# A change to a kernel

A Trainium2 kernel in raw Bass. Each change is traced through the code before it is run; then its result is given, and at the end why.

## The inputs

From the reference program:

~~~python
kernel_name = 'mk_gnn_ffn_d2_gnn_r16_6b0e25'
~~~

The reference program's inputs, by name, type and shape:

~~~text
x: float32 [1250, 768]
src: int32 [40000]
dst: int32 [40000]
L0_gnn_W1s: float32 [768, 768]
L0_gnn_b1s: float32 [768]
L0_gnn_W1d: float32 [768, 768]
L0_gnn_b1d: float32 [768]
L0_gnn_attn1: float32 [8, 96]
L0_gnn_ln1_w: float32 [768]
L0_gnn_ln1_b: float32 [768]
L0_gnn_Wos: float32 [768, 768]
L0_gnn_bos: float32 [768]
L0_gnn_Wod: float32 [768, 768]
L0_gnn_bod: float32 [768]
L0_gnn_attno: float32 [1, 768]
L0_gnn_lno_w: float32 [768]
L0_gnn_lno_b: float32 [768]
L0_ffn_phi: float32 [768, 32, 32]
L0_ffn_scale: float32 [1]
L0_ffn_w1: float32 [32, 768, 192]
L0_ffn_b1: float32 [32, 192]
L0_ffn_w2: float32 [32, 192, 768]
L0_ffn_b2: float32 [32, 768]
L1_gnn_W1: float32 [768, 768]
L1_gnn_b1: float32 [768]
L1_gnn_W2: float32 [768, 768]
L1_gnn_b2: float32 [768]
L1_ffn_router_w: float32 [768, 8]
L1_ffn_router_b: float32 [8]
L1_ffn_w1: float32 [8, 768, 1152]
L1_ffn_b1: float32 [8, 1152]
L1_ffn_w2: float32 [8, 1152, 768]
L1_ffn_b2: float32 [8, 768]
~~~

## The kernel

This version passes the check below. Parts that the changes do not touch are left out, as marked.

~~~python
from contextlib import ExitStack
import concourse.bass as bass
from concourse import mybir
ALU = mybir.AluOpType
ACT = mybir.ActivationFunctionType
AX = mybir.AxisListType
F32 = mybir.dt.float32
I32 = mybir.dt.int32
U32 = mybir.dt.uint32
FR = mybir.dt.float32r
F16, BF16 = mybir.dt.float16, mybir.dt.bfloat16
U16 = mybir.dt.uint16
P = 128
NODES, D = 1250, 768
NB = -(-NODES // P)
ROWS = NB * P
LAST = NODES - (NB - 1) * P
KD = D // P
EDGES = 40000
WIDE, NARROW = 4, P // 4
WIDE_GROUPS = -(-EDGES // (P * WIDE))
WIDE_BLOCKS = -(-NODES // NARROW)
WIDE_VISITS = WIDE_GROUPS + WIDE_BLOCKS - 1
# ... lines 24 to 33 stand in the diff
assert VQ <= P
PAIR_VISITS = -(-EDGES // (2 * P)) + NB - 1
PAIR_RING = 8
# ... lines 37 to 41 left out
HEADS = 8
BANK = 512
ds = bass.ds
# ... lines 45 to 49 left out
class Chain:
    def __init__(self, eng, sem):
        self.eng, self.sem, self.base, self.i, self.per, self.n = eng, sem, 0, None, 0, 0
# ... lines 53 to 59 left out
    def __call__(self, ins):
        ins.then_inc(self.sem, 1)
        self.n += 1
        at = self.base + self.n
        self.eng.wait_ge(self.sem, at if self.i is None else self.i * self.per + at)
        return ins
class Scope(ExitStack):
# ... lines 67 to 74 left out
    def sb(self, name, shape, dt=F32):
        return self.enter_context(self.nc.sbuf_tensor(f"{self.name}_{name}", shape, dt))
    def ps(self, name, shape):
        return self.enter_context(self.nc.psum_tensor(f"{self.name}_{name}", shape, F32))
    def sem(self, name):
        self.sems.append(self.nc.alloc_semaphore(f"{self.name}_{name}"))
        return self.sems[-1]
def head_width(heads):
    he = D // heads + 3
# ... lines 84 to 88 left out
def layer_norms(nc, dve, chain, H, X, W, weight=None, bias=None, row=None, dealt=False, scale=None, st=None):
# ... lines 90 to 96 left out
        last = nc.vector.bn_aggr(W.mv[:, b, :], st[:, b])
# ... lines 98 to 110 left out
    for b in range(NB):
        to, at = H[:, b, :], X[:, b, 0:D]
        if dealt:
            to, at = to.rearrange("p (k q) -> p k q", k=KD), at.rearrange("p (q k) -> p k q", k=KD)
        last = nc.vector.tensor_scalar(to, at, W.mv[:, b, 0:1], W.rstd[:, b:b + 1], ALU.subtract, ALU.mult)
# ... lines 116 to 126 left out
def inverse_roots(nc, dve, chain, W, val, root, out):
    W.n += 1
    dve.sem_inc(W.s_val, 1)
# ... lines 130 to 135 left out
def square_roots(nc, act, W, val, root):
    W.m += 1
    act.wait_ge(W.s_val, W.m)
# ... lines 139 to 145 stand in the diff
        tile_no, unit = c.sb("tile_no", [TQ, 4], I32), c.sb("unit", [TQ, 4], I32)
        tile_nof, unitf = c.sb("tile_nof", [TQ, 4]), c.sb("unitf", [TQ, 4])
        rest, restf = c.sb("rest", [TQ, 4], I32), c.sb("restf", [TQ, 4])
        start = c.sb("start", [TQ, 3, 4])
        steps = c.sb("steps", [P, NEAR_LIST])
        visit_no = c.sb("visit_no", [VQ, VN])
        before = [c.sb(f"before{n}", [TQ, 4, visits], BF16) for n, (_, _, visits) in enumerate(LISTS)]
        ones, onesb = c.sb("ones", [P, P]), c.sb("onesb", [P, P], BF16)
        near_hot, pair_hot = c.sb("near_hot", [TQ, 4, NEAR_LIST]), c.sb("pair_hot", [TQ, 4, PAIR_VISITS, 2])
# ... lines 155 to 159 left out
        blocks = c.sb("blocks", [1, NEAR_VISITS])
# ... lines 161 to 165 left out
        near_u, pair_u = psU[:, 0:NEAR_LIST], psU[:, NEAR_LIST:NEAR_LIST + PAIR_VISITS]
# ... lines 167 to 172 left out
        s_gi, s_id, s_iota, s_cast, s_v = (c.sem(n) for n in ("gi", "ident", "iota", "cast", "v"))
        s_before, s_units, s_hot, s_lists, s_local = (c.sem(n) for n in ("before", "units", "hot", "listed", "local"))
# ... lines 175 to 177 left out
        def _(sp):
            sp.wait_ge(s_zero, 2)
            for j, e, s_e in ((1, dst, s_dst), (0, src, s_src)):
# ... lines 181 to 183 left out
                sp.dma_start(rows[whole:whole + 1, j, 3, 0:full - whole * P], e[3 * TQ * P + whole * P:EDGES].rearrange("(t p) -> t p", t=1)).then_inc(s_e, 16)
            sp.wait_ge(s_zero, 3)
            sp.dma_start(R.X[:, 0:NB - 1, :], x[0:(NB - 1) * P, :].rearrange("(b p) d -> p b d", p=P)).then_inc(s_x, 16)
            sp.dma_start(R.X[0:LAST, NB - 1, :], x[(NB - 1) * P:NODES, :]).then_inc(s_x, 16)
# ... lines 188 to 196 left out
        def _(pool):
# ... lines 198 to 200 left out
            nc.gpsimd.iota(steps[:], [[1, NEAR_LIST]], 0, 0, **lax).then_inc(s_iota, 1)
            nc.gpsimd.iota(visit_no[:], [[VQ, VN]], 0, 1, **lax).then_inc(s_iota, 1)
            nc.gpsimd.iota(R.minus_near[:], [[1, 1]], 0, -1, **lax).then_inc(s_iota, 1)
# ... lines 204 to 208 left out
        def _(dve):
# ... lines 210 to 217 left out
            nc.vector.memset(R.X[:, NB - 1, :], 0.0).then_inc(s_zero, 1)
            dve.wait_ge(s_gi, 1)
# ... lines 220 to 226 stand in the diff
                nc.vector.tensor_single_scalar(unit[:], firsts, bits, ALU.arith_shift_right)
                chain(nc.vector.tensor_single_scalar(rest[:], tile_no[:], tiles - 1, ALU.bitwise_and))
# ... lines 229 to 233 left out
                for q in range(4):
                    last = nc.vector.tensor_scalar(before[n][:, q, :], steps[0:TQ, 0:visits], start[:, n, q:q + 1], None, ALU.is_ge)
# ... lines 236 to 256 left out
                nc.vector.tensor_scalar(R.turn[:, q], pair_tile[0:VQ].rearrange("p v k -> p (v k)"), near_tile[:, q:q + 1], None, ALU.is_equal)
            chain(nc.vector.tensor_tensor(shift[:], near_tile[:], visit_no[:], ALU.subtract))
# ... lines 259 to 264 stand in the diff
            chain(nc.vector.tensor_scalar(down[:], down[:], float(P), None, ALU.mult))
            dve.wait_ge(s_x, 32)
# ... lines 267 to 271 left out
            dve.sem_inc(s_local, 1)
# ... lines 273 to 275 left out
            own = R.ends[:, 0, :, 1:P + 1]
# ... lines 277 to 330 left out
GATHERED = 8
# ... lines 332 to 339 left out
def first_spread(nc, act, R, s_one, s_away, s_spread):
    act.wait_ge(s_one, 1)
    act.wait_ge(R.s_dsts[0], 16)
    nc.scalar.activation(R.away[:, 0], R.dsts[:, 0, :], ACT.Abs, bias=R.minus_near[:]).then_inc(s_away, 1)
    act.wait_ge(s_away, 1)
    nc.scalar.activation(R.spread[:, 0].rearrange("p k e -> p (k e)"), R.away[:, 0], ACT.Relu, scale=-1.0, bias=R.one[:]).then_inc(s_spread, 1)
def project(nc, R, name, weights, table, biases, attn, heads):
    hd, he = D // heads, head_width(heads)
    width = heads * he
    with Scope(nc, name) as c:
        w = [c.sb("w0", [P, KD, D]), R.X[:, 0:KD, :]]
        bias = [c.sb(f"bias{j}", [P, D]) for j in range(2)]
        spare = R.L[:].rearrange("p h n -> p (h n)")
# ... lines 353 to 364 stand in the diff
        def _(sp):
            for j in range(2):
# ... lines 367 to 373 left out
            for s in range(2):
                sp.dma_start(R.dsts[:, s, :], R.near_rows[s * 4:s * 4 + 4, :].rearrange("k p -> (k p)").partition_broadcast(P)).then_inc(R.s_dsts[s], 16)
# ... lines 376 to 393 stand in the diff
                for s in range(2):
                    b = i * 2 + s
                    act.wait_ge(s_turn, b + 1)
                    nc.scalar.copy(rows, blk(R.H, b)).then_inc(s_rows, 1)
                    act.wait_ge(s_turn, b + 2)
                    act.wait_ge(s_mm, b * 4 + 4)
                    nc.scalar.copy(rowsT[s][:].rearrange("p (a k) q -> p a (k q)", a=2), psT[s][:, :, 0:HALF]).then_inc(s_turned, 1)
# ... lines 401 to 408 left out
        def _(dve):
            chain = Chain(dve, s_v)
            dve.sem_inc(s_mm, 8)
            dve.sem_inc(s_taken, 4)
            def byhead(t):
                return t.rearrange("p (h e) -> p h e", h=heads)
            outs = byhead(out[:])
            nc.vector.memset(R.one[:], 1.0).then_inc(s_one, 1)
# ... lines 417 to 425 stand in the diff
            nc.vector.memset(scaled[:, :, hd + 1:hd + 2], 1.0)
            nc.vector.memset(scaled[:, :, hd + 2:hd + 3], -1.0)
# ... lines 428 to 443 stand in the diff
                    dve.wait_ge(s_mm, b * 4 + a + 9)
                    o = outs[:, a * hh:(a + 1) * hh, 0:hd] if heads > 1 else outs[:, :, cut]
# ... lines 446 to 452 stand in the diff
                    dve.wait_ge(s_mm, b * 4 + a + 11)
                    nc.vector.tensor_tensor(dest[:, cut], psO[1][:, a, 0:HALF], bias[1][:, cut], ALU.add).then_inc(s_taken, 1)
                    dve.wait_ge(s_taken, b * 4 + 7 + a)
                    own = dest[:, cut].rearrange("p (h e) -> p h e", h=hh)
                    to, rest = high[:, some, 0:hd], low[:, some, 0:hd]
                    chain(nc.vector.tensor_copy(to, own))
# ... lines 459 to 465 stand in the diff
            def turn(b, s):
                pe.wait_ge(s_rows, b + 1)
                pe.wait_ge(s_turned, b + 1)
                for k in range(KD):
                    last = nc.tensor.transpose(psT[s][:, k // 3, (k % 3) * P:(k % 3 + 1) * P], rows[:, k * P:(k + 1) * P], R.ident[:])
# ... lines 471 to 490 left out
def logits_copied(nc, R, name, fs, heads, begun):
    hd, he = D // heads, head_width(heads)
    width = heads * he
    half = width // 2
    RING = GATHERED
    PAIRS = BATCHES // 2
    with Scope(nc, name) as c:
        at, away, one, spread = R.at, R.away, R.one, R.spread
        g, s_g = gathered(R, width), R.s_near
        dsts, s_d = R.dsts, R.s_dsts
        zr = c.sb("zr", [P, 4, width])
        psZ = [c.ps(f"psZ{k}", [P, 2, BANK]) for k in range(4)]
        s_v, s_away, s_spread, s_copied, s_mm, s_part = (c.sem(x) for x in ("v", "away", "spread", "copied", "mm", "part"))
# ... lines 504 to 506 left out
        def _(sp):
            def load(t, s):
                sp.wait_ge(s_away, t + 1)
                sp.dma_start(dsts[:, s, :], R.near_rows[0:NEAR_VISITS].rearrange("(t k) p -> t (k p)", k=4)[ds(t, 1), :].squeeze(0).partition_broadcast(P)).then_inc(s_d[s], 16)
# ... lines 511 to 515 left out
        def _(act):
            act.sem_inc(s_spread, 3)
            act.sem_inc(s_away, 3)
            act.sem_inc(s_mm, 8)
            def distances(t, s, i):
                act.wait_ge(s_d[s], i * 16 + 16)
                act.wait_ge(s_spread, t + 1)
                nc.scalar.activation(away[:, s], dsts[:, s, :], ACT.Abs, bias=R.minus_near[:]).then_inc(s_away, 1)
            def one_hots(t, s):
                act.wait_ge(s_mm, t * 4 + 4)
                act.wait_ge(s_away, t + 3)
                nc.scalar.activation(spread[:, s].rearrange("p k e -> p (k e)"), away[:, s], ACT.Relu, scale=-1.0, bias=one[:]).then_inc(s_spread, 1)
# ... lines 528 to 534 stand in the diff
                    t = i * 2 + s + 1
                    copy(i * 8 + s * 4, s * 4, i)
                    distances(t, 1 - s, i + s)
                    copy(i * 8 + s * 4 + 1, s * 4 + 1, i)
                    copy(i * 8 + s * 4 + 2, s * 4 + 2, i)
                    one_hots(t, 1 - s)
                    copy(i * 8 + s * 4 + 3, s * 4 + 3, i)
            for j in range(4):
                copy(BATCHES * 4 - 4 + j, j, PAIRS)
        @block.gpsimd
# ... lines 545 to 551 stand in the diff
        @block.vector
# ... lines 553 to 559 stand in the diff
                if heads > 1:
                    for h in range(heads):
                        lo, hi = h * he, (h + 1) * he
                        last = nc.vector.scalar_tensor_tensor(out=zr[:, k, lo:hi], in0=psZ[k][:, lo // half, lo % half:lo % half + he], scalar=0.0, in1=at[:, lo:hi],
                                                              op0=ALU.max, op1=ALU.mult, accum_out=R.L[:, h, ds(n, 1)])
                else:
                    last = nc.vector.scalar_tensor_tensor(out=zr[:, k, :].rearrange("p (a e) -> p a e", a=2), in0=psZ[k][:, :, 0:half], scalar=0.0,
                                                          in1=at[:].rearrange("p (a e) -> p a e", a=2), op0=ALU.max, op1=ALU.mult, accum_out=R.L[:, 0, ds(n, 1)])
# ... lines 568 to 571 left out
            for j in range(4):
                reduce(BATCHES * 4 - 4 + j, j)
            dve.wait_ge(s_part, NEAR_VISITS + 4)
        @block.tensor
        def _(pe):
            def visit(n, j, t):
                k = j % 4
                b = pe.value_load(R.near_block[0:1, ds(n, 1)], min_val=0, max_val=NEAR_BLOCKS - 1)
# ... lines 580 to 591 stand in the diff
                    visit(i * 8 + j, j, i * 2 + j // 4)
            for j in range(4):
                visit(BATCHES * 4 - 4 + j, j, BATCHES - 1)
def edge_softmax(nc, R, name, heads, summed, table=None, width=0):
    W = P + 2
    with Scope(nc, name) as c:
        S = c.sb("S", [VQ, VN, heads, W])
# ... lines 599 to 654 left out
        def _(act):
            act.wait_ge(s_same, 1)
            for q in range(VN):
                nc.scalar.copy(pen[:, 1, q, :, 1:P], bcast(same[:, q], 1, heads)).then_inc(s_pen, 1)
            if summed:
                for b in range(NB):
                    nc.scalar.activation(R.sums[:, b].rearrange("p (c i) -> p c i", c=NB), bcast(R.ident[:], 1, NB), ACT.Copy, scale=0.0).then_inc(s_empty, 1)
            for q in range(VN):
                act.wait_ge(s_exp, q + 1)
                nc.scalar.activation(S[:, q, :, 1:P + 1], S[:, q, :, 1:P + 1], ACT.Exp, scale=-1.0).then_inc(s_exped, 1)
            for h in range(heads):
                act.wait_ge(s_ret, h + 1)
                cols = TILES if summed else NEAR_VISITS
                nc.scalar.copy(R.L[:, h, 0:cols], banks[:, h, 0:cols]).then_inc(s_retd, 1)
        @block.gpsimd
        def _(pool):
            if summed:
                nc.gpsimd.iota(numbers[:], [[1, TILES]], 0, 0, allow_small_or_imprecise_dtypes=True).then_inc(s_numbers, 1)
                pool.wait_ge(s_blank, 1)
                for b in range(NB):
                    nc.gpsimd.tensor_copy(R.counts[:, b, b * P:(b + 1) * P], R.ident[:]).then_inc(s_empty, 1)
            else:
                nc.gpsimd.memset(strip[:], 0.0).then_inc(s_strip, 1)
                pool.wait_ge(s_strip, 1)
                nc.gpsimd.tensor_copy(strip[:, ROWS - P:ROWS], R.ident[:]).then_inc(s_strip, 1)
# ... lines 680 to 684 left out
        def _(dve):
# ... lines 686 to 701 left out
            dve.sem_inc(s_same, 1)
# ... lines 703 to 715 left out
            for n in range(max(1, VN * heads // 4)):
                dve.wait_ge(s_turn, n + 1)
                to = S[:, n * 4 // heads, n * 4 % heads:n * 4 % heads + 4, 1:P + 1] if heads > 1 else S[:, :, 0, 1:P + 1]
# ... lines 719 to 727 left out
            dve.sem_inc(s_side, 1)
# ... lines 729 to 749 left out
            dve.sem_inc(s_carry, 1)
# ... lines 751 to 755 left out
            for q in it:
# ... lines 757 to 759 left out
                dve.sem_inc(s_exp, 1)
def aggregate(nc, R, name, table, width, heads):
    cols = width + 1
    cuts = [(0, width // 2), (width // 2, cols)]
    he = width // heads
    RING, DEEP, BANKS, OWN = PAIR_RING, 4, 3, 3
# ... lines 766 to 768 left out
    with Scope(nc, name) as c:
# ... lines 770 to 776 left out
        s_mm, s_sel, s_add = c.sem("mm"), c.sem("sel"), c.sem("add")
        block = c.enter_context(nc.Block())
        @block.gpsimd
        def _(pool):
            nc.gpsimd.memset(R.acc[:, OWN:NB], 0.0).then_inc(s_cleared, 1)
            for n in range(RING, 2 * PAIR_VISITS):
                pool.wait_ge(s_mm, n - RING + 1 + 8)
                nc.gpsimd.indirect_dma_start(
                    out=g[:, n % RING, 0:width], out_offset=None, in_=table,
                    in_offset=bass.IndirectOffsetOnAxis(ap=R.pair_src[:, n:n + 1], axis=0)).then_inc(s_g[n % RING], 16)
        @block.vector
        def _(dve):
            chain = Chain(dve, s_v)
            chain(nc.vector.memset(g[:, :, width:cols], 1.0))
            dve.sem_inc(s_mm, 8)
            dve.sem_inc(s_add, 2 * BANKS)
            dve.sem_inc(s_w[0], 2)
            def make(v, u, i):
                j = u % DEEP
                dve.wait_ge(s_mm, v * 2 + 2)
                nc.vector.tensor_tensor(sel[:, j], bcast(R.nodes[:, 0:P], 1, 2), bcast(R.pair_dst[:, ds(v * 2, 2)], 2, P), ALU.is_equal).then_inc(s_sel, 1)
# ... lines 798 to 800 left out
                nc.vector.tensor_tensor(rows, rows, bcast(weights[u % 2], 2, he), ALU.mult).then_inc(s_w[0], 1)
# ... lines 802 to 819 left out
            dve.wait_ge(s_add, (PAIR_VISITS + BANKS) * 2)
        @block.scalar
        def _(act):
            def show(v, j):
                act.wait_ge(s_w[0], v + 1)
                nc.scalar.copy(weights[j % 2], R.L[:, :, ds(v * 2, 1)].squeeze(2)).then_inc(s_weights, 1)
# ... lines 826 to 856 left out
def edge_sums(nc, R, name, table, rows, x, room):
    UP = 2.0 ** 15
    DEEP = 4
    BATCH = NB // 2
    fetches, by_scalar = (2, 1, 2, 2), (1, 1, 1, 0)
    SCALAR = sum(by_scalar)
    with Scope(nc, name) as c:
# ... lines 864 to 872 left out
        s_v, s_nodes, s_cast, s_minus, s_away, s_eq, s_sel, s_pick, s_mm = (
            c.sem(n) for n in ("v", "nodes", "cast", "minus", "away", "eq", "sel", "pick", "mm"))
        s_part, s_add, s_rows, s_x = c.sem("part"), c.sem("add"), c.sem("rows"), c.sem("x")
# ... lines 876 to 896 left out
        def _(act):
# ... lines 898 to 900 left out
            def make(i, j):
# ... lines 902 to 904 left out
                nc.scalar.activation(away[:], nodes[:], ACT.Abs, bias=minus[:, ds(grp * WIDE, 1)]).then_inc(s_away, 1)
# ... lines 906 to 908 left out
            act.sem_inc(s_pick, 1)
# ... lines 910 to 915 left out
        def _(dve):
# ... lines 917 to 920 left out
            dve.sem_inc(s_cast, 1)
            w = R.L[:, 0, 0:TILES]
            high, low = weight[:, :, 0], weight[:, :, 1]
            chain(nc.vector.tensor_scalar(high, w, UP, None, ALU.mult))
            chain(nc.vector.scalar_tensor_tensor(out=low, in0=w, scalar=UP, in1=high, op0=ALU.mult, op1=ALU.subtract))
            dve.sem_inc(s_mm, DEEP)
            dve.sem_inc(s_add, DEEP)
            groups, blocks = ([dve.alloc_register(f"{name}_{what}{j}") for j in range(DEEP)] for what in ("group", "block"))
# ... lines 929 to 931 left out
            def make(v, j):
# ... lines 933 to 935 left out
                own = sel[:, j, :, 2, :]
                nc.vector.tensor_tensor(own, bcast(nodes[:, ds(own_block * NARROW, NARROW)], 1, WIDE), bcast(R.dst[:, ds(grp * WIDE, WIDE)], 2, NARROW), ALU.is_equal).then_inc(s_eq, 1)
# ... lines 938 to 940 left out
                nc.vector.tensor_tensor(sel[:, j, :, 0:2, :], bcast(own, 2, 2), bcast(weight[:, ds(grp * WIDE, WIDE), :], 3, NARROW), ALU.mult).then_inc(s_sel, 1)
            def add(v, j):
                own_block = dve.snap(blocks[j], min_val=0, max_val=WIDE_BLOCKS - 1)
                sums, counts = (t[:, :, ds(own_block * NARROW, NARROW)].rearrange("p (a b) q -> p a b q", a=2) for t in (R.sums, R.counts))
                high, low, edges = (psC[j][:, :, 0:BATCH * 3 * NARROW].rearrange("p a (b k q) -> p a b k q", b=BATCH, k=3)[:, :, :, k, :] for k in range(3))
                dve.wait_ge(s_mm, v + 1 + DEEP)
                dve.wait_ge(s_add, v + DEEP)
                nc.vector.tensor_tensor(sums, sums, low, ALU.add).then_inc(s_part, 1)
                nc.vector.tensor_tensor(counts, counts, edges, ALU.add)
                dve.wait_ge(s_part, v + 1)
                nc.vector.tensor_tensor(sums, sums, high, ALU.add).then_inc(s_add, 1)
# ... lines 952 to 968 left out
            dve.wait_ge(s_add, WIDE_VISITS + DEEP)
        @block.tensor
        def _(pe):
            def multiply(i, j):
# ... lines 973 to 978 left out
                for b in range(NB):
                    to = psC[j][:, b // BATCH, b % BATCH * 3 * NARROW:(b % BATCH + 1) * 3 * NARROW]
                    for k in range(WIDE):
                        own = pick[j][:, k, b * P:(b + 1) * P] if k < WIDE - n else fetched[j][:, k - WIDE + n, b * P:(b + 1) * P]
# ... lines 983 to 989 left out
def finish_project(nc, R, name, heads, acc, weight, bias, weights, table, biases, attn):
    hd, he = D // heads, head_width(heads)
    width = head_width(1)
    AHEAD = 2
    with Scope(nc, name) as c:
        W = Roots(c)
        spare = R.L[:].rearrange("p h n -> p (h n)")
# ... lines 997 to 1000 left out
        w = [c.sb("w0", [P, KD, D]), R.X[:, 0:KD, :]]
# ... lines 1002 to 1014 stand in the diff
        def _(sp):
# ... lines 1016 to 1024 left out
            for s in range(2):
                sp.dma_start(R.dsts[:, s, :], R.near_rows[s * 4:s * 4 + 4, :].rearrange("k p -> (k p)").partition_broadcast(P)).then_inc(R.s_dsts[s], 16)
# ... lines 1027 to 1039 stand in the diff
            def exponential(b):
                act.wait_ge(s_low, b + 1)
# ... lines 1042 to 1049 left out
            def turned(b):
# ... lines 1051 to 1053 left out
                nc.scalar.copy(rowsT[b % 2][:].rearrange("p (a k) q -> p a (k q)", a=2), psT[b % 2][:, :, 0:HALF]).then_inc(s_turned, 1)
# ... lines 1055 to 1075 left out
        def _(dve):
            chain = Chain(dve, s_v)
# ... lines 1078 to 1086 stand in the diff
            by_head = acc[:, :, 0:heads * he].rearrange("p b (h e) -> p b h e", h=heads)
            chain(nc.vector.tensor_scalar(den[:], by_head[:, :, :, hd:hd + 1], 1e-30, None, ALU.max))
            chain(nc.vector.reciprocal(den[:], den[:]))
            def divide(b):
                nc.vector.tensor_tensor(v[b % 2][:].rearrange("p (h e) -> p h e", h=heads), by_head[:, b, :, 0:hd], den[:, b].broadcast_to([P, heads, hd]), ALU.mult).then_inc(s_low, 1)
            def normalise(b):
                y, at_b = v[b % 2][:], slice(b, b + 1)
                dve.wait_ge(s_exp, b + 1)
                chain(nc.vector.scalar_tensor_tensor(out=y, in0=y, scalar=0.0, in1=e, op0=ALU.max, op1=ALU.add))
                dve.sem_inc(s_done, 1)
# ... lines 1097 to 1102 left out
                dve.sem_inc(s_val, 1)
# ... lines 1104 to 1110 left out
                chain(nc.vector.tensor_tensor(t, t, W.val[:, at_b], ALU.mult))
                chain(nc.vector.tensor_scalar(t, t, -0.5, 1.5, ALU.mult, ALU.add))
# ... lines 1113 to 1123 stand in the diff
                    cut = slice(a * HALF, (a + 1) * HALF)
# ... lines 1125 to 1130 stand in the diff
                    cut = slice(a * HALF, (a + 1) * HALF)
                    dve.wait_ge(s_mm, b * 4 + a + 3)
                    nc.vector.tensor_tensor(dest[:, cut], psO[1][:, a, 0:HALF], plus[1][:, cut], ALU.add).then_inc(s_taken, 1)
                    dve.wait_ge(s_taken, b * 4 + 3 + a)
                    chain(nc.vector.tensor_copy(high[:, cut], dest[:, cut]))
# ... lines 1136 to 1142 stand in the diff
                    nc.vector.memset(R.at[:, D + 2:D + 3], -1.0)
                    if width > D + 3:
# ... lines 1145 to 1195 left out
def mix_soft(nc, R, name, rows, store, phi, weight, bias, scale, disp, comb, normed, ph, squares, sums):
    LAG = 5
    MIXED = ((0, HALF), (HALF, D + 4))
    with Scope(nc, name) as c:
# ... lines 1200 to 1203 left out
        val, root, rstd, part = (c.sb(x, [P, NB]) for x in ("val", "root", "rstd", "part"))
# ... lines 1205 to 1215 left out
        s_rows, s_turn, s_turned, s_mm, s_sub, s_exp = (c.sem(x) for x in ("rows", "turn", "turned", "mm", "sub", "exp"))
# ... lines 1217 to 1235 left out
        def _(act):
# ... lines 1237 to 1255 left out
            def turned(b):
# ... lines 1257 to 1259 left out
                nc.scalar.copy(rowsT[b % 2][:].rearrange("p (a k) q -> p a (k q)", a=2), turned_of[b][:, :, 0:HALF]).then_inc(s_turned, 1)
            def exponentials(b):
                act.wait_ge(s_sub, b + 1)
                nc.scalar.activation(comb[b], logits_of[b][:].rearrange("p a (k q) -> p (a k) q", q=P), ACT.Exp, bias=rm[:, b % 2:b % 2 + 1],
                                     accum_out=sums[:, b:b + 1]).then_inc(s_exp, 1)
# ... lines 1265 to 1289 left out
        def _(dve):
# ... lines 1291 to 1302 left out
            def divisors(b):
# ... lines 1304 to 1308 left out
                dve.sem_inc(s_den, 1)
            def finish(b):
# ... lines 1311 to 1317 left out
                dve.sem_inc(s_val, 1)
# ... lines 1319 to 1436 left out
        s_mm, s_copy = c.sem("mm"), c.sem("copy")
# ... lines 1438 to 1457 left out
def soft_experts(nc, R, name, hidden_weights, b1, w2, b2, slotsT, eo, room, h, comb, spare):
    G, SHARED = EXPERTS // 4, P // 2
    with Scope(nc, name) as c:
# ... lines 1461 to 1485 left out
        def _(act):
# ... lines 1487 to 1490 left out
            for g in range(G):
# ... lines 1492 to 1497 left out
                for odd in range(2):
                    half = slice(odd * SHARED, (odd + 1) * SHARED)
                    for rows, m, n in ((slice(0, P), 0, odd), (half, 1, 2)):
                        to, at = (t.rearrange("p (a b q) -> p a b q", a=2, b=2)[:, :, odd, :] for t in (hT[rows, m, :], psT[rows, n, :]))
# ... lines 1502 to 1586 left out
        s_mm, s_add, s_stats, s_v, s_val, s_root, s_high = (c.sem(x) for x in ("mm", "add", "stats", "v", "val", "root", "high"))
# ... lines 1588 to 1635 left out
def gcn_layers(nc, R, name, layers):
    GROUPS = ((0, 7), (7, 9), (9, 10))
    CHUNKS = ((0, 4), (4, 7), (7, 10))
    STRIP = slice(P - 32, P)
    MANY = 2048.0
    with Scope(nc, name) as c:
# ... lines 1642 to 1656 left out
        s_took, s_copied_rows, s_filled, s_mix, s_turned, s_mm, s_taken, s_out, s_high = (
            c.sem(x) for x in ("took", "copied_rows", "filled", "mix", "turned", "mm", "taken", "out", "high"))
# ... lines 1659 to 1662 left out
        s_last, s_last_root, s_row = c.sem("last"), c.sem("last_root"), c.sem("row")
# ... lines 1664 to 1711 left out
        def _(dve):
# ... lines 1713 to 1783 left out
            for g, (lo, hi) in enumerate(((0, BANK), (BANK, 2 * BANK), (2 * BANK, ROWS))):
                dve.wait_ge(s_took, g + 1)
                own = counts[STRIP, NB - 1, lo:hi]
# ... lines 1787 to 1893 left out
ME, MHID, TOP = 8, 1152, 2
SIDE = P // 2
# ... lines 1896 to 1901 left out
PAIRED = NB * TOP
# ... lines 1903 to 1912 left out
        rows = self.w1[ds(e, 1)].squeeze(0).rearrange("(k p) h -> p k h", p=P)[:, q * n:(q + 1) * n, :]
# ... lines 1914 to 1916 left out
        rows = self.w2[ds(e, 1)].squeeze(0).rearrange("(k p) d -> p k d", p=P)[:, q * n:(q + 1) * n, :]
# ... lines 1918 to 1920 left out
def route(nc, R, name, wr, br, rows_table, out, weights):
    with Scope(nc, name) as c:
        w, bias = c.sb("w", [P, KD, ME]), c.sb("bias", [ME, 1])
        restT, lg = c.sb("restT", [P, KD, ROWS - 2 * BANK]), c.sb("lg", [ME, ROWS])
        cols = [weights.first[1][:, :, 0:BANK], weights.first[1][:, :, BANK:2 * BANK], restT[:]]
# ... lines 1926 to 1932 left out
        blocks, blocksi = c.sb("blocks", [P, ME]), c.sb("blocksi", [P, ME], I32)
# ... lines 1934 to 1950 left out
        s_w, s_v, s_c, s_turn, s_turned, s_mm = (c.sem(x) for x in ("weights", "v", "consts", "turn", "turned", "mm"))
# ... lines 1952 to 1987 left out
        def _(dve):
            chain = Chain(dve, s_v)
            def turned(b):
                dve.wait_ge(s_turn, b + 1)
                to = cols[b // 4][:, :, b % 4 * P:(b % 4 + 1) * P]
# ... lines 1993 to 2077 left out
            for n in range(0, PAIRED, PAIRED // 4):
                part = slice(n, n + PAIRED // 4)
# ... lines 2080 to 2082 left out
            for s in range(2):
                part = slice(s * SIDE, (s + 1) * SIDE)
# ... lines 2085 to 2128 left out
def experts(nc, R, name, rows_table, weights, b2, out):
    THIRD = MHID // PARTS
    with Scope(nc, name) as c:
        w1t, w2t, s_w1, s_w2 = weights.first, weights.second, weights.s_first, weights.s_second
        b1t, s_b1 = weights.bias, weights.s_bias
        rows = [R.H[:, s, :] for s in range(2)]
# ... lines 2135 to 2186 left out
        def _(pool):
# ... lines 2188 to 2195 left out
            for i in range(MP):
                pool.wait_ge(s_scaled, i + 1)
                if i:
                    pool.wait_ge(s_put, 32 * i)
                    pool.sem_inc(s_landed, 1)
                for s in range(2):
                    nc.gpsimd.indirect_dma_start(out=out, out_offset=bass.IndirectOffsetOnAxis(ap=R.slots[:, i, 2 + s:3 + s], axis=0), in_=y[i % 2], in_offset=None,
                                                 bounds_check=NODES - 1, oob_is_err=False, compute_op=ALU.add).then_inc(s_put, 16)
# ... lines 2204 to 2209 left out
        def _(act):
            for i in range(MP):
# ... lines 2212 to 2215 left out
                for q in range(PARTS):
                    act.wait_ge(s_cross, i * PARTS + q + 1)
                    n = KH // PARTS
                    nc.scalar.copy(hT[:, q * n:(q + 1) * n, :].rearrange("p k q -> p (k q)"), psT[:, q, 0:n * P]).then_inc(s_crossed, 1)
# ... lines 2220 to 2301 left out
def program(nc, A, out):
    with ExitStack() as ctx:
        def sb(name, shape, dt=F32):
            return ctx.enter_context(nc.sbuf_tensor(name, shape, dt))
        class R:
            pass
        R.ident = sb("ident", [P, P])
        R.nodes = sb("nodes", [P, P])
        R.X = sb("X", [P, NB, D])
        h_at = -(-nc.sbuf_base // 32) * 32
        R.H = sb("H", [P, NB, D])
        sb("wider", [P, 8 * NB])
        R.dinv = sb("dinv", [P, NB])
        R.st = sb("st", [P, NB, 2, 6])
        R.mv, R.rstd = sb("mv", [P, NB, 2]), sb("rstd", [P, NB])
        R.eye = nc.dram_tensor("eye", (ROWS, ROWS), F16, kind="Internal").ap()
        stored = nc.dram_tensor("stored", (P, NB, ROWS), U16, kind="Internal").ap()
        R.near_rows = nc.dram_tensor("near_rows", (NEAR_LIST, P), BF16, kind="Internal").ap()
        def table(name, width, rows=ROWS):
            return nc.dram_tensor(name, (rows, width), F32, kind="Internal").ap()
        def spreading(n, width):
            room = ExitStack()
            R.at, R.one = room.enter_context(nc.sbuf_tensor(f"attn{n}", [P, width], F32)), room.enter_context(nc.sbuf_tensor(f"one{n}", [P, 1], F32))
            R.away = room.enter_context(nc.sbuf_tensor(f"away{n}", [P, 2, 4 * P], F32))
            R.spread = room.enter_context(nc.sbuf_tensor(f"spread{n}", [P, 2, 4, P], FR))
            return room
        soft = ctx.enter_context(ExitStack())
        with ExitStack() as gat:
            def keep(name, shape, dt=F32):
                return gat.enter_context(nc.sbuf_tensor(name, shape, dt))
# ... lines 2332 to 2335 left out
            pairs_at = -(-(nc.sbuf_base - 2 * 2 * PAIR_VISITS * 4) // 32) * 32
            assert pairs_at + 2 * 4 * P * 2 <= nc.sbuf_base
            R.near_block, R.pair_block = keep("near_block", [1, NEAR_VISITS], I32), keep("pair_block", [1, PAIR_VISITS], I32)
            R.turn = keep("turn", [VQ, VN, 2 * PAIR_VISITS])
            R.minus_near, R.near_tile = keep("minus_near", [P, 1]), keep("near_tile", [VQ, VN])
            keep("rest", [P, (lists_at + 6 * ROWS * 2 - nc.sbuf_base) // 4 + 1])
            assert nc.sbuf_base >= lists_at + 6 * ROWS * 2
            R.src, R.dst = keep("src", [P, TILES], I32), keep("dst", [P, TILES])
# ... lines 2344 to 2350 stand in the diff
            s_nears = [[apart_sems.sem(f"near{n}{j}") for j in range(GATHERED)] for n in range(2)]
            layers = ((1, HEADS, "W1s", "W1d", "b1s", "b1d", "attn1", "ln1_w", "ln1_b"),
                      (2, 1, "Wos", "Wod", "bos", "bod", "attno", "lno_w", "lno_b"))
            for n, heads, ws, wd, bs, bd, at, lw, lb in layers:
                ws, wd, bs, bd, at, lw, lb = (A["L0_gnn_" + x] for x in (ws, wd, bs, bd, at, lw, lb))
                at = at.rearrange("h d -> (h d)")
                width = heads * head_width(heads)
# ... lines 2358 to 2372 stand in the diff
                    aggregate(nc, R, "a1", before, cols, many)
                    R.s_dsts, R.s_near = s_dsts[1], s_nears[1]
                    R.dsts = nc.alloc_sbuf_tensor_at("dsts2", [P, 2, 4 * P], BF16, offset=pairs_at)
                    with spreading(2, width):
                        finish_project(nc, R, "f1", many, R.acc[:], lw, lb, [ws, wd], fs, [bs, bd], at)
                        logits_copied(nc, R, "l2", fs, heads, BEGUN)
            R.counts = soft.enter_context(nc.sbuf_tensor("counts", [P, NB, ROWS], U16, side="right"))
            counts_at = nc.sbuf_top
            slotsT = nc.alloc_sbuf_tensor_at("slotsT", [P, KD, SE], F32, offset=counts_at)
            rows = nc.alloc_sbuf_tensor_at("rows", [P, NB, width], F32, offset=h_at)
            R.sums = soft.enter_context(nc.sbuf_tensor("summed", [P, NB, ROWS], F32, side="right"))
# ... lines 2384 to 2386 left out
        with soft:
            sums = soft.enter_context(nc.sbuf_tensor("sums", [P, NB], F32))
            room = soft.enter_context(nc.sbuf_tensor("room2", [P, NB * SE], F32, side="right"))
# ... lines 2390 to 2408 left out
            R.high = nc.alloc_sbuf_tensor_at("high", [P, NB, D], FR, offset=high_at)
            soft_combine(nc, R, "m4", comb, eo, sums, R.st[:], stored)
        with ExitStack() as gcn:
            R.room = gcn.enter_context(nc.sbuf_tensor("room", [P, NB * ROWS], F32, side="right"))
            R.excess = nc.alloc_sbuf_tensor_at("excess", [P, NB, ROWS], BF16, offset=counts_at)
            gcn.enter_context(nc.sbuf_tensor("high_room", [P, (high_at - nc.sbuf_base) // 4 + NB * D], F32))
            R.low = nc.alloc_sbuf_tensor_at("low", [P, NB, D], FR, offset=h_at)
            gcn_layers(nc, R, "gc", ((A["L1_gnn_W1"], A["L1_gnn_b1"]), (A["L1_gnn_W2"], A["L1_gnn_b2"])))
        R.slots = sb("slots", [P, MP, 4], I32)
        R.block_expert = sb("block_expert", [1, MB], I32)
        R.block_fresh = sb("block_fresh", [1, MB], I32)
# ... lines 2420 to 2443 left out
~~~

## The check

Each version is built for the chip and then run in the instruction-level simulator with its race detector on. The run must end, and the outputs must be finite and agree with the reference within bounds. A version can fail by a data race, a semaphore race, a deadlock, NaN or inf, wrong values, a read of memory that it has not written, or a refusal by the build. The simulator fills memory that was never written with NaN and refuses most reads of bytes that still belong to an earlier tile.

## Change 1, to the kernel above

~~~diff
--- before.py
+++ after.py
@@ -24,10 +24,11 @@
 FETCHED = 2
 TILES = WIDE_GROUPS * WIDE
 TQ = TILES // 4
-NEAR = P // 2
-NEAR_BLOCKS = -(-NODES // NEAR)
-NEAR_VISITS = -(-EDGES // P) + NEAR_BLOCKS - 1
-BATCHES = NEAR_VISITS // 4
+NEAR = P
+NEAR_BLOCKS = NB
+BATCHES = -(-(-(-EDGES // P) + NEAR_BLOCKS - 1) // 8) * 2 - 1
+BATCHES += 2 * (BATCHES * 4 < -(-EDGES // P) + NEAR_BLOCKS - 1)
+NEAR_VISITS = BATCHES * 4
 VN = 3
 VQ = -(-NEAR_VISITS // VN)
 NEAR_LIST = VN * VQ
@@ -139,7 +140,7 @@
     nc.scalar.activation(root[:], val[:], ACT.Sqrt).then_inc(W.s_root, 1)
 def setup(nc, R, x, src, dst):
     EARLY = 3
-    LISTS = ((1, 6, NEAR_LIST), (2, 7, PAIR_VISITS), (WIDE, 5, WIDE_VISITS))
+    LISTS = ((1, 7, NEAR_LIST), (2, 7, PAIR_VISITS), (WIDE, 5, WIDE_VISITS))
     with Scope(nc, "set") as c:
         rows = c.sb("rows", [TQ, 2, 4, P], I32)
         rowsf = c.sb("rowsf", [TQ, 2, 4, P])
@@ -220,7 +221,6 @@
             nc.vector.tensor_copy(onesb[:], ones[:])
             dve.wait_ge(s_iota, 4)
             chain(nc.vector.tensor_copy(tile_nof[:], tile_no[:]))
-            nc.vector.tensor_scalar(R.minus_near[NEAR:P, :], R.minus_near[NEAR:P, :], float(NEAR), None, ALU.add)
             dve.wait_ge(s_dst, 48)
             firsts = rows[:, 1, :, 0:1].squeeze(2)
             for n, (tiles, bits, visits) in enumerate(LISTS):
@@ -259,6 +259,8 @@
             chain(nc.vector.tensor_scalar(shift[:], shift[:], float(NEAR), None, ALU.mult))
             for u, visits, to in ((near_u, NEAR_VISITS, R.near_block), (pair_u, PAIR_VISITS, R.pair_block), (wide_u, WIDE_VISITS, R.wide_block)):
                 chain(nc.vector.tensor_tensor(blocks[:, 0:visits], steps[0:1, 0:visits], u[0:1, 0:visits], ALU.subtract))
+                if u is near_u:
+                    chain(nc.vector.tensor_scalar(blocks[:, 0:visits], blocks[:, 0:visits], float(NEAR_BLOCKS - 1), None, ALU.min))
                 chain(nc.vector.tensor_copy(to[:], blocks[:, 0:visits]))
             nc.vector.tensor_copy(R.wide_group[:], wide_u[0:1])
             chain(nc.vector.tensor_tensor(down[:], pair_u, steps[:, 0:PAIR_VISITS], ALU.subtract))
@@ -353,12 +355,11 @@
         at, rows, dest = (spare[:, n * D:(n + 1) * D] for n in range(3))
         rowsT = [c.sb(f"rowsT{s}", [P, KD, P]) for s in range(2)]
         out = c.sb("out", [P, width])
-        high_, low_ = (c.sb(x, [P, width], FR) for x in ("high", "low"))
+        junk = c.sb("junk", [P, D])
         psT = [c.ps(f"psT{s}", [P, 2, BANK]) for s in range(2)]
         psO = [c.ps(f"psO{j}", [P, 2, BANK]) for j in range(2)]
         s_w, s_b, s_v = [c.sem(f"weights{j}") for j in range(2)], c.sem("biases"), c.sem("v")
         s_rows, s_turn, s_turned, s_mm, s_taken, s_out, s_store = (c.sem(x) for x in ("rows", "turn", "turned", "mm", "taken", "out", "store"))
-        s_parts, s_moved, s_free = c.sem("parts"), c.sem("moved"), c.sem("free")
         s_one, s_away, s_spread, s_half = c.sem("one"), c.sem("away"), c.sem("spread"), c.sem("half")
         block = c.enter_context(nc.Block())
         @block.sync
@@ -376,18 +377,10 @@
             for b in range(NB):
                 sp.wait_ge(s_out, b + 1)
                 sp.dma_start(table[b * P:(b + 1) * P, :], out[:]).then_inc(s_store, 16)
-                sp.wait_ge(s_parts, b + 1)
-                for h in range(2):
-                    own, other = slice(h * NEAR, (h + 1) * NEAR), slice((1 - h) * NEAR, (2 - h) * NEAR)
-                    sp.dma_start(R.fd[own, b * 2 + h, :].bitcast(F32), high_[own].bitcast(F32)).then_inc(s_moved, 16)
-                    sp.dma_start(R.fd[other, b * 2 + h, :].bitcast(F32), low_[own].bitcast(F32)).then_inc(s_moved, 16)
-                sp.wait_ge(s_moved, 64 * (b + 1))
-                sp.sem_inc(s_free, 1)
             sp.wait_ge(s_store, 16 * (1 + NB))
         @block.scalar
         def _(act):
             act.sem_inc(s_store, 16)
-            act.sem_inc(s_free, 1)
             act.sem_inc(s_turn, 1)
             act.sem_inc(s_turned, 2)
             with act.Fori(0, NB // 2) as i:
@@ -417,9 +410,9 @@
             nc.vector.memset(outs[:, :, hd:hd + 1], 1.0)
             if he > hd + 3:
                 nc.vector.memset(outs[:, :, hd + 3:he], 0.0)
-            for r in (high_, low_):
-                cols = byhead(r[:].bitcast(F32))
-                nc.vector.memset(cols[:, :, hd:he], 0.0)
+            for part in range(2):
+                cols = R.fd[:, :, part, :].bitcast(F32).rearrange("p b (h e) -> p b h e", h=heads)
+                nc.vector.memset(cols[:, :, :, hd:he], 0.0)
             dve.wait_ge(s_b, 48)
             scaled = byhead(R.at[:])
             nc.vector.memset(scaled[:, :, hd:hd + 1], 0.0)
@@ -428,16 +421,15 @@
             if he > hd + 3:
                 nc.vector.memset(scaled[:, :, hd + 3:he], 0.0)
             chain(nc.vector.tensor_scalar(scaled[:, :, 0:hd], byhead(at), 0.8, None, ALU.mult))
-            def linear(low, rows, to):
+            def linear(rows, to):
                 for h in range(heads):
-                    last = nc.vector.scalar_tensor_tensor(out=low[:, h, 0:hd].bitcast(F32), in0=rows(h), scalar=0.2, in1=at[:, h * hd:(h + 1) * hd],
+                    last = nc.vector.scalar_tensor_tensor(out=junk[:, h * hd:(h + 1) * hd], in0=rows(h), scalar=0.2, in1=at[:, h * hd:(h + 1) * hd],
                                                           op0=ALU.mult, op1=ALU.mult, accum_out=to(h))
                 return chain(last)
             with dve.Fori(0, NB) as b:
                 chain.loop(b, 4)
                 dve.wait_ge(s_store, b * 16 + 16)
-                dve.wait_ge(s_free, b + 1)
-                high, low = byhead(high_[:]), byhead(low_[:])
+                high, low = (byhead(R.fd[:, ds(b, 1), part, :].squeeze(1)) for part in range(2))
                 hh = max(1, heads // 2)
                 for a in range(2):
                     cut = slice(a * HALF, (a + 1) * HALF)
@@ -446,7 +438,7 @@
                     p, q = (t.rearrange("p (h e) -> p h e", h=hh) for t in (psO[0][:, a, 0:HALF], bias[0][:, cut]))
                     nc.vector.tensor_tensor(o, p, q, ALU.add).then_inc(s_taken, 1)
                 dve.wait_ge(s_taken, b * 4 + 6)
-                linear(low, lambda h: outs[:, h, 0:hd], lambda h: outs[:, h, hd + 1:hd + 2])
+                linear(lambda h: outs[:, h, 0:hd], lambda h: outs[:, h, hd + 1:hd + 2])
                 nc.vector.tensor_scalar(outs[:, :, hd + 2:hd + 3], outs[:, :, hd + 1:hd + 2], -1.0, None, ALU.mult).then_inc(s_out, 1)
                 for a in range(2):
                     cut, some = slice(a * HALF, (a + 1) * HALF), slice(a * hh, (a + 1) * hh)
@@ -459,7 +451,6 @@
                     lasts = nc.vector.tensor_tensor(rest, own, to.bitcast(F32), ALU.subtract)
                     if a == 0:
                         chain(lasts)
-                lasts.then_inc(s_parts, 1)
             chain.end(NB)
         @block.tensor
         def _(pe):
@@ -528,7 +519,7 @@
             def copy(n, j, i):
                 act.wait_ge(s_g[j], i * 16 + 16)
                 act.wait_ge(s_part, n + 1)
-                nc.scalar.copy(psZ[j % 4][:, 1, 0:half], g[:, j, half:width]).then_inc(s_copied, 1)
+                nc.scalar.copy(psZ[j % 4][:, :, 0:half], g[:, j, :].rearrange("p (a e) -> p a e", a=2)).then_inc(s_copied, 1)
             act.wait_ge(s_begun, 1)
             with act.Fori(0, PAIRS) as i:
                 for s in range(2):
@@ -545,7 +536,7 @@
         def _(pool):
             first_gathers(nc, R, fs, width, begun, RING)
             for n in range(RING, NEAR_VISITS):
-                pool.wait_ge(s_mm, n - RING + 9)
+                pool.wait_ge(s_copied, n - RING + 1)
                 nc.gpsimd.indirect_dma_start(
                     out=g[:, n % RING, :], out_offset=None, in_=fs,
                     in_offset=bass.IndirectOffsetOnAxis(ap=R.near_src[:, n:n + 1], axis=0)).then_inc(s_g[n % RING], 16)
@@ -553,7 +544,8 @@
         def _(dve):
             chain = Chain(dve, s_v)
             dve.sem_inc(s_part, 4)
-            chain(nc.vector.memset(R.L[:, :, NEAR_VISITS:NEAR_LIST], 0.0))
+            if NEAR_LIST > NEAR_VISITS:
+                chain(nc.vector.memset(R.L[:, :, NEAR_VISITS:NEAR_LIST], 0.0))
             def reduce(n, j):
                 k = j % 4
                 dve.wait_ge(s_mm, n + 9)
@@ -580,12 +572,14 @@
                 if k == 0:
                     pe.wait_ge(s_spread, t + 3)
                 pe.wait_ge(s_copied, n + 1)
-                rows = R.fd[:, ds(b, 1), :].squeeze(1)
-                nc.tensor.matmul(psZ[k][:, 0, 0:half], spread[:, j // 4, k, :], rows[:, 0:half], start=True, stop=True)
-                nc.tensor.matmul(psZ[k][:, 1, 0:half], spread[:, j // 4, k, :], rows[:, half:width], start=False, stop=True, skip_group_check=True)
-                nc.tensor.matmul(psZ[k][:, 0, 0:half], R.ident[:], g[:, j, 0:half], start=False, stop=True, skip_group_check=True).then_inc(s_mm, 1)
+                for a in range(2):
+                    for part in range(2):
+                        last = nc.tensor.matmul(psZ[k][:, a, 0:half], spread[:, j // 4, k, :], R.fd[:, ds(b, 1), part, a * half:(a + 1) * half].squeeze(1),
+                                                start=False, stop=True, skip_group_check=True)
+                last.then_inc(s_mm, 1)
             for k in range(4):
-                last = nc.tensor.matmul(psZ[k][:, 1, 0:half], spread[:, 0, k, :], R.fd[:, 0, half:width], start=True, stop=True)
+                for a in range(2):
+                    last = nc.tensor.matmul(psZ[k][:, a, 0:half], spread[:, 0, k, :], R.fd[:, 0, 0, a * half:(a + 1) * half], start=True, stop=True)
             last.then_inc(s_begun, 1)
             with pe.Fori(0, PAIRS) as i:
                 for j in range(8):
@@ -1002,13 +996,12 @@
         plus, at = [R.X[:, KD + j, :] for j in range(2)], R.X[:, KD + 2, :]
         rowsT = [c.sb(f"rowsT{s}", [P, KD, P]) for s in range(2)]
         out = c.sb("out", [P, width])
-        high, low = (c.sb(x, [P, width], FR) for x in ("high", "low"))
+        junk = c.sb("junk", [P, D])
         psT = [c.ps(f"psT{s}", [P, 2, BANK]) for s in range(2)]
         psO = [c.ps(f"psO{j}", [P, 2, BANK]) for j in range(2)]
         s_ln, s_w, s_b, s_v = c.sem("norm"), [c.sem(f"weights{j}") for j in range(2)], c.sem("biases"), c.sem("v")
         s_low, s_exp, s_side, s_done, s_val, s_root, s_normed = (c.sem(x) for x in ("low", "exp", "side", "done", "variance", "rooted", "normed"))
         s_turn, s_turned, s_mm, s_taken, s_out, s_store = (c.sem(x) for x in ("turn", "turned", "mm", "taken", "out", "store"))
-        s_parts, s_moved, s_free = c.sem("parts"), c.sem("moved"), c.sem("free")
         s_one, s_away, s_spread = c.sem("one"), c.sem("away"), c.sem("spread")
         block = c.enter_context(nc.Block())
         @block.sync
@@ -1027,13 +1020,6 @@
             for b in range(NB):
                 sp.wait_ge(s_out, b + 1)
                 sp.dma_start(table[b * P:(b + 1) * P, :], out[:]).then_inc(s_store, 16)
-                sp.wait_ge(s_parts, b + 1)
-                for h in range(2):
-                    own, other = slice(h * NEAR, (h + 1) * NEAR), slice((1 - h) * NEAR, (2 - h) * NEAR)
-                    sp.dma_start(R.fd[own, b * 2 + h, :].bitcast(F32), high[own].bitcast(F32)).then_inc(s_moved, 16)
-                    sp.dma_start(R.fd[other, b * 2 + h, :].bitcast(F32), low[own].bitcast(F32)).then_inc(s_moved, 16)
-                sp.wait_ge(s_moved, 64 * (b + 1))
-                sp.sem_inc(s_free, 1)
             sp.wait_ge(s_store, 16 * NB)
         @block.scalar
         def _(act):
@@ -1078,9 +1064,6 @@
             nc.vector.memset(out[:, D:D + 1], 1.0)
             if width > D + 3:
                 nc.vector.memset(out[:, D + 3:width], 0.0)
-            for r in (high, low):
-                cols = r[:].bitcast(F32)
-                nc.vector.memset(cols[:, D:width], 0.0)
             nc.vector.memset(R.one[:], 1.0).then_inc(s_one, 1)
             degree, inverse = c_degree[:], R.dinv[:]
             chain(nc.vector.tensor_scalar(degree, acc[:, :, heads * he:heads * he + 1].squeeze(2), 1.0, None, ALU.add))
@@ -1113,11 +1096,10 @@
                 chain(nc.vector.tensor_tensor(inv, inv, t, ALU.mult))
                 nc.vector.scalar_tensor_tensor(out=R.H[:, b, :], in0=R.H[:, b, :], scalar=inv, in1=bs[:], op0=ALU.mult, op1=ALU.add).then_inc(s_normed, 1)
             def linear(at_rows, to):
-                return chain(nc.vector.scalar_tensor_tensor(out=low[:, 0:D].bitcast(F32), in0=at_rows, scalar=0.2, in1=at, op0=ALU.mult, op1=ALU.mult, accum_out=to))
+                return chain(nc.vector.scalar_tensor_tensor(out=junk[:], in0=at_rows, scalar=0.2, in1=at, op0=ALU.mult, op1=ALU.mult, accum_out=to))
             def project(b):
                 if b:
                     dve.wait_ge(s_store, b * 16)
-                    dve.wait_ge(s_free, b)
                 else:
                     dve.wait_ge(s_b, 48)
                 for a in range(2):
@@ -1125,6 +1107,8 @@
                     dve.wait_ge(s_mm, b * 4 + a + 1)
                     nc.vector.tensor_tensor(out[:, cut], psO[0][:, a, 0:HALF], plus[0][:, cut], ALU.add).then_inc(s_taken, 1)
                 dve.wait_ge(s_taken, b * 4 + 2)
+                high, low = (R.fd[:, b, part, :] for part in range(2))
+                nc.vector.memset(R.fd[:, b, :, D:width].bitcast(F32), 0.0)
                 linear(out[:, 0:D], out[:, D + 1:D + 2])
                 nc.vector.tensor_scalar(out[:, D + 2:D + 3], out[:, D + 1:D + 2], -1.0, None, ALU.mult).then_inc(s_out, 1)
                 for a in range(2):
@@ -1136,7 +1120,6 @@
                     lasts = nc.vector.tensor_tensor(low[:, cut], dest[:, cut], high[:, cut].bitcast(F32), ALU.subtract)
                     if a == 0:
                         chain(lasts)
-                lasts.then_inc(s_parts, 1)
                 if b == 0:
                     nc.vector.memset(R.at[:, D:D + 1], 0.0)
                     nc.vector.memset(R.at[:, D + 1:D + 2], 1.0)
@@ -2344,7 +2327,7 @@
             R.wide_src = keep("wide_src", [P, FETCHED, WIDE_VISITS], I32)
             R.wide_group, R.wide_block = keep("wide_group", [1, WIDE_VISITS], I32), keep("wide_block", [1, WIDE_VISITS], I32)
             setup(nc, R, A["x"], A["src"], A["dst"])
-            R.L = gat.enter_context(nc.sbuf_tensor("L", [P, HEADS, NEAR_LIST], F32))
+            R.L = gat.enter_context(nc.sbuf_tensor("L", [P, HEADS, max(NEAR_LIST, 2 * PAIR_VISITS)], F32))
             apart_sems = gat.enter_context(Scope(nc, "gt"))
             s_dsts = [[apart_sems.sem(f"dsts{n}{s}") for s in range(2)] for n in range(2)]
             R.s_fetched = [apart_sems.sem(f"fetched{j}") for j in range(PAIR_RING)]
@@ -2358,15 +2341,15 @@
                 fs = table(f"fs{n}", width)
                 if n == 1:
                     R.s_dsts, R.s_near = s_dsts[0], s_nears[0]
-                    with nc.sbuf_tensor("fd1", [P, NEAR_BLOCKS, width], FR) as R.fd, nc.sbuf_tensor("dsts1", [P, 2, 4 * P], BF16) as R.dsts, spreading(1, width):
+                    with nc.sbuf_tensor("fd1", [P, NEAR_BLOCKS, 2, width], FR) as R.fd, nc.sbuf_tensor("dsts1", [P, 2, 4 * P], BF16) as R.dsts, spreading(1, width):
                         project(nc, R, "p1", [ws, wd], fs, [bs, bd], at, heads)
                         logits_copied(nc, R, "l1", fs, heads, BEGUN)
                     R.fetched = R.X[:, 0:LENT, :].rearrange("p b d -> p (b d)")[:, 0:PAIR_RING * (width + 1)].rearrange("p (n d) -> p n d", n=PAIR_RING)
                     edge_softmax(nc, R, "s1", heads, False, fs, width)
                     first = fs, width, heads, lw, lb
                     continue
-                with nc.sbuf_tensor("fd2", [P, NEAR_BLOCKS * width + 16], FR) as fd:
-                    R.fd = fd[:, 0:NEAR_BLOCKS * width].rearrange("p (n e) -> p n e", e=width)
+                with nc.sbuf_tensor("fd2", [P, NEAR_BLOCKS * 2 * width + 16], FR) as fd:
+                    R.fd = fd[:, 0:NEAR_BLOCKS * 2 * width].rearrange("p (n k e) -> p n k e", k=2, e=width)
                     before, cols, many, lw, lb = first
                     acc_at = (nc.sbuf_base - NB * (cols + 1) * 4) // 32 * 32
                     R.acc = nc.alloc_sbuf_tensor_at("acc1", [P, NB, cols + 1], F32, offset=acc_at)
~~~

### Trace

1. Hunks in order.
 - Constants: `NEAR` 64→128, `NEAR_BLOCKS` 20→10, new `BATCHES` and `NEAR_VISITS`.
 - `LISTS`: shift 6→7. The `minus_near` fix-up on partitions 64 and up goes.
 - `blocks` for the near list are capped at 9.
 - `project`: `high_`/`low_` become `junk`. The four moving DMAs and `s_parts`, `s_moved`, `s_free` go. DVE writes `R.fd[:, b, part]`.
 - `logits_copied`: ScalarE copies both halves of `g` into `psZ`, the gather waits on `s_copied`, the matmuls become 2×2 over halves and parts, and the start matmuls cover both banks. The tail memset is guarded.
 - `finish_project`: the same, with an in-loop memset.
 - `L` gets `max(NEAR_LIST, 2 * PAIR_VISITS)`; `fd1` and `fd2` are reshaped.

2. Constants. ceil(40000/128)=313, plus 9 is 322. ceil(322/8)=41, so `BATCHES` = 81. 81*4=324 ≥ 322, so nothing is added. `NEAR_VISITS` = 324, `VQ` = 108, `NEAR_LIST` = 324. Before: 332, 111, 333. `PAIR_VISITS` = 157+9 = 166, so 2*166 = 332. `L` is [P, 8, 332]. `near_u` and `pair_u` fill 490 columns, fewer than before.

3. Setup. Can a padded visit index a block past the end? Visit 323 on tile 312 gives 323-312=11; `ALU.min` with 9 brings it inside `max_val=NEAR_BLOCKS - 1`. With `NEAR` 128 the iota -p is the right bias for every partition, so the removed `tensor_scalar` is not needed.

4. `project`. Removed waits: `s_parts`, `s_moved`, `s_free`. They guarded the moving DMAs and the reuse of `high_`/`low_`; each trip now writes its own `R.fd` block, which PE reads only in the next block scope. Chained calls per trip: one `linear`, two `tensor_copy`, one `chain(lasts)`, hence 4, as in `chain.loop(b, 4)`. `junk` is rewritten only after the chained wait. The columns `hd:he` of both parts are zeroed for all ten blocks, so every operand of a later matmul has a writer. `low` takes a float32r result of `tensor_tensor`, as before.

5. Does `fd2` writing overrun `R.acc`, which lies in its tail? With width 772, a block is 2*772*4=6176 bytes and `fd2` is 61824 bytes, as before. With `cols`+1 = 793, `acc` takes 31720 bytes and begins near 30080. `project(4)` ends at 30880, inside acc block 0; `project(8)` ends at 55584, 25504 into `acc`, inside acc block 8 (which starts at 25376). `project(9)` ends inside block 9. Thus `divide(b)` must precede `project(b)`; it must anyway, because projection uses the normalised rows. The zeroing of `D:width` was placed inside `project(b)`, so it does not strike `acc` early.

6. `logits_copied` accumulation. The start matmuls set the bits for columns 0:half of both banks of each `psZ[k]`. The Trainium skill's PSUM page says ScalarE writes leave the bits alone and a matmul without the first flag adds where the bit is set. `act.wait_ge(s_begun, 1)` puts the copies after them; PE completes matmuls in order. Each output is within one bank (half ≤ 400).

7. Ring. For n=8 the gather waits `s_copied` ≥ 1, the copy of visit 0, the only remaining reader of slot 0. For n=323 it waits 316, copy 315, slot 3. PE no longer reads `g`. Copy n waits `s_part` ≥ n+1 with 4 preloaded, thus reduce n-4 is done. Reduce n waits `s_mm` ≥ n+9 with 8 preloaded. Tail: visits 320..323 use slots 0..3 with i=40, as `PAIRS` = 40. These counts close.

8. Tail memset. `NEAR_LIST` equals `NEAR_VISITS`, so it is skipped. The reduces write `R.L[:, h, 0:324]` only. Who writes columns 324..331, and who reads them?

9. The first softmax has `summed` False. Its return copy is `cols = TILES if summed else NEAR_VISITS` and `nc.scalar.copy(R.L[:, h, 0:cols], banks[:, h, 0:cols])`. The returned data is in pair order, since `R.turn` is [VQ, VN, 2 * PAIR_VISITS], 332 columns. Before the change `NEAR_VISITS` was also 332, so the copy covered every column. Now it stops at 324. No hunk alters this line.

10. `aggregate` reads `R.L[:, :, ds(v*2, 1)]` in `show`. If v runs over the 166 pair visits, as `(PAIR_VISITS + BANKS) * 2` implies, v=161 reads column 322, which was copied; v=162 reads 324, v=165 reads 330, neither copied. Their weights are not this softmax's. The enlarged `L` keeps the read in bounds but supplies no writer.

11. Which bytes are they? `L` is 8*332*4 = 10624 bytes and is allocated just after `setup`'s scope closes, so apparently over that scope's tensors. `spare` in `project` uses flat elements 0..2303. For heads 0 to 5, column 324 is at most 5*332+324=1984, inside it: stale projection data, finite. Head 6 is element 2316 and head 7 is 2648, beyond it. Byte 10592 lands past `rows` and `rowsf` (8192) and past `steps` and the small ones, probably inside `before0`, written on partitions 0..78 only. So head 7's read takes bytes of a setup tensor, and bytes probably never written on the upper partitions.

12. Could a left-out line write these columns? Lines 599 to 654 and 703 to 760 of `edge_softmax` are not all printed; the printed return path to `L` is the one copy. The matmul into `banks` is also hidden. In the summed softmax `cols` is `TILES` = 316, which the change leaves alone.

13. Weighing. The ring, the PSUM bits and the `acc` overlap close. The missing writer for `L` columns 324..331 holds on every schedule and is met in the first aggregation, at visit 162. The reading is of bytes of an earlier setup tensor or never written, which the simulator should refuse; should it pass, NaN through head 7 or wrong weights for the last pairs of edges would follow. The forecast is a failure by a read of unwritten or foreign bytes, with NaN and wrong values as the next likely forms.

Verdict before the run: it reads memory that it has not written, or goes out of bounds (chance of passing: 12 in 100).

### Result

The version read memory that it had not written, or went out of bounds.

~~~text
RuntimeError: Attempt to read data for sbuf tensor L (id: 62) accessed memory that's potentially conflicting with
  - set_steps (line 77, 
~~~

## Trying a fix

Step 9 found it. The cut message names `L` and `set_steps`, declared at its line 77. Head 6 at column 324 is byte 9264 of `L`, likely inside `steps`; step 11 placed only head 7. The return copy must supply 2*166 = 332 columns.

~~~diff
--- before.py
+++ after.py
@@ -659,5 +659,5 @@
             for h in range(heads):
                 act.wait_ge(s_ret, h + 1)
-                cols = TILES if summed else NEAR_VISITS
+                cols = TILES if summed else 2 * PAIR_VISITS
                 nc.scalar.copy(R.L[:, h, 0:cols], banks[:, h, 0:cols]).then_inc(s_retd, 1)
         @block.gpsimd
~~~

The copy now writes columns 0 to 331 of every head, which covers both columns that `show` reads at visit 165. `L` has 332 columns and one bank holds 512. The risk is the left-out matmul into `banks`: if it also stops at `NEAR_VISITS`, the copy reads unwritten PSUM. `R.turn` has 332 columns, which makes a full-width product likely. A later fault in the second layer could still show. Chance of passing: 77 in 100.

The patched version passed the check.

The run confirms that the wider return copy is enough for the check; the patched version was not run on a chip. The patch cures the fault and gives up nothing of the change. The forecast's "both columns that `show` reads" is false: `ds(v * 2, 1)` is a single column, 330 at visit 165. Its full-width product was a guess at left-out lines. No other place to mend shows in the printed code.

## Why change 1 failed

Every column that a reader uses must hold its own value by then. The return copy is the only printed source of these values, so its bound must cover the order of the data. The returned weights are in pair order, so the bound is `2 * PAIR_VISITS`, not `NEAR_VISITS`. Only the equality of the two counts protected this line before. From the code, a chip would be harmed: it would multiply gathered rows of the last pair visits by stale bytes instead of their weights (not run).

The trace in hindsight. The forecast was right, and the deciding steps 9 and 10 hold. Step 11 is incomplete: it works out a byte for head 7 but none for head 6, whose byte fits the tensor that the message names. That layout assumes a common base for `L` and the setup scope, and the message prints no reading line, so this reader is likely, not proved. Step 5 rests on widths 772 and 793 from left-out lines, and steps 10 and 12 on the unprinted loops of `aggregate` and `edge_softmax`. The patched version, which differs only in the copy, passed; that bears out the missing columns as the fault, whichever line read them, and settles the `acc` overlap, ring and PSUM doubts for the simulator.

To carry over. When a retiling changes one of two counts that happened to be equal, check every use of the changed name for places that really meant the other count, here a copy of pair-ordered weights bounded by the near-visit count.
